# A change to a kernel

A Trainium2 kernel in raw Bass. Each change is traced through the code before it is run; then its result is given, and at the end why.

## The inputs

From the reference program:

~~~python
kernel_name = 'mk_early_fusion_d2_tok_img256_r4_02622d'
~~~

The reference program's inputs, by name, type and shape:

~~~text
x: float32 [8, 3, 64, 64]
txt: float32 [8, 77, 64]
L0_tok_ln1_g: float32 [192]
L0_tok_ln1_b: float32 [192]
L0_tok_W1: float32 [192, 64]
L0_tok_b1: float32 [64]
L0_tok_ln2_g: float32 [64]
L0_tok_ln2_b: float32 [64]
L0_tok_Wp1: float32 [64, 64]
L0_tok_bp1: float32 [64]
L0_tok_lnp_g: float32 [64]
L0_tok_lnp_b: float32 [64]
L0_tok_Wp2: float32 [64, 64]
L0_tok_bp2: float32 [64]
L0_attn_ln_g: float32 [64]
L0_attn_ln_b: float32 [64]
L0_attn_w_qkv: float32 [64, 768]
L0_attn_w_out: float32 [256, 64]
L0_attn_b_out: float32 [64]
L0_attn_res_kernel: float32 [8, 1, 33, 1]
L0_ffn_Wr: float32 [64, 8]
L0_ffn_br: float32 [8]
L0_ffn_ln_g: float32 [8, 64]
L0_ffn_ln_b: float32 [8, 64]
L0_ffn_W1: float32 [8, 64, 256]
L0_ffn_b1: float32 [8, 256]
L0_ffn_W2: float32 [8, 256, 64]
L0_ffn_b2: float32 [8, 64]
L1_attn_e: float32 [4, 512, 64]
L1_attn_p: float32 [512, 64]
L1_attn_ln_scale: float32 [64]
L1_attn_W_q: float32 [8, 64, 64]
L1_attn_W_k: float32 [8, 64, 64]
L1_attn_W_v: float32 [8, 64, 64]
L1_attn_W_o: float32 [64, 512]
L1_attn_gamma: float32 [1, 8, 1, 1]
L1_ffn_sW1: float32 [64, 64]
L1_ffn_sb1: float32 [64]
L1_ffn_sW2: float32 [64, 128]
L1_ffn_sb2: float32 [128]
L1_ffn_sW3: float32 [128, 64]
L1_ffn_sb3: float32 [64]
L1_ffn_eW1: float32 [4, 64, 128]
L1_ffn_eb1: float32 [4, 128]
L1_ffn_eW2: float32 [4, 128, 64]
L1_ffn_eb2: float32 [4, 64]
L1_ffn_eW3: float32 [4, 64, 64]
L1_ffn_eb3: float32 [4, 64]
L1_ffn_gW: float32 [64, 4]
L1_ffn_gb: float32 [4]
~~~

## The kernel

This version passes the check below. Parts that the changes do not touch are left out, as marked.

~~~python
import itertools
from contextlib import ExitStack
import numpy as np
import concourse.bass as bass
from concourse import mybir
F32 = mybir.dt.float32
F32R = mybir.dt.float32r
ALU = mybir.AluOpType
ACT = mybir.ActivationFunctionType
AX = mybir.AxisListType
B = 8
D = 64
# ... lines 13 to 23 left out
BP = B // 2
# ... lines 25 to 34 left out
NP = 270
TT = 90
NT = 3
SW = NL + DH
ITERS = 6
EPS = 1e-5
PF = 192
E0 = 8
EH = 256
# ... lines 44 to 49 left out
C_ID, C_CEN, C_AVG, C_AVP, C_D, C_NS, C_IOTA, C_EPS, C_EPS2, C_DV, C_KW, C_II, C_SEL = (
    0, 128, 256, 384, 512, 603, 635, 643, 644, 645, 646, 648, 712)
C_W = 712 + E0 * 128
def shape_constants():
# ... lines 54 to 66 left out
    c[:, C_EPS2] = EPS * EPS
    c[:, C_DV] = 1.0
    c[0, C_DV] = ROOT
    c[:, C_KW:C_KW + 2] = 1.0
# ... lines 71 to 79 stand in the diff
V_W = 28
W_P1, W_P2, W_QKV, W_S1, W_S2, W_E1, W_Q, W_K, W_VT, W_OT, W_F1 = (
    0, 64, 128, 1664, 1728, 1856, 2368, 2880, 3392, 3904, 4416)
W_W = 4416 + E0 * EH
# ... lines 84 to 87 left out
X_B1, X_SB2, X_EB1, X_EB2, X_GAM, X_GAR, X_BR, X_GB, X_S3, X_E2, X_E3, X_WO, X_F2, X_B2, X_SB3, X_EB3 = (
    0, 16, 17, 21, 23, 31, 33, 41, 45, 109, 365, 621, 749, 1773, 1777, 1778)
X_RB, X_GW = 1780, 1780 + 2 * E0
X_W = X_GW + 2 * E1
LOOP4 = ["d_x", "d_norm", "d_q2", "d_q", "d_k", "d_qa", "d_ka", "d_sq", "d_v", "d_vm", "d_s", "d_cl", "d_e", "d_pv", "d_half", "d_res"]
def program(nc, xpatch, txt, w1, ln1, vec, mat, wide, const, taps, out):
    with ExitStack() as ctx:
        def sb(name, shape, dt=F32):
            return ctx.enter_context(nc.sbuf_tensor(name, shape, dt))
        sems = {}
        def sem(name):
            if name not in sems:
                sems[name] = nc.alloc_semaphore(name=name)
            return sems[name]
# ... lines 102 to 105 left out
        PS = ctx.enter_context(nc.psum_tensor("PS", [128, 8, 512], F32))
        CO = sb("CO", [128, C_W])
        VE = sb("VE", [128, V_W])
        MA = sb("MA", [128, W_Q])
        MF = sb("MF", [128, E0 * EH])
        MQ = sb("MQ", [128, 2 * H * D])
        HALVES = (slice(0, D), slice(D, 128))
        WI = sb("WI", [128, X_W])
        ident = CO[:, C_ID:C_ID + 128]
        NG = sb("NG", [128, H + 2])
        FB1 = sb("FB1", [128, 2 * E0])
        WU = sb("WU", [1, 3])
# ... lines 118 to 124 stand in the diff
        AA = sb("AA", [128, B, H, SW])
        first = ExitStack()
        def fs(name, shape, dt=F32):
            return first.enter_context(nc.sbuf_tensor(name, shape, dt))
        TP = fs("TP", [128, H, T0W + N - T1C])
        HU = fs("HU", [128, BP, U])
# ... lines 131 to 134 left out
        def spin(n, bank=7, low=0):
# ... lines 136 to 152 left out
        def warm(function, n=0):
            nc.scalar.activation(WU[:, n:n + 1], CO[0:1, 0:1], function)
# ... lines 155 to 183 left out
        with nc.Block() as block:
            @block.sync
            def _(sp):
                sp.dma_start(CO[:, C_AVP:C_AVP + 128], const[:, C_AVP:C_AVP + 128]).then_inc(sem("patches"), 16)
                sp.dma_start(XA0[:, :], xpatch[0:128, :]).then_inc(sem("patches"), 16)
                sp.dma_start(XA1[:, :], xpatch[128:PF, :]).then_inc(sem("patches"), 16)
                sp.dma_start(CO[:, 0:C_AVP], const[:, 0:C_AVP]).then_inc(sem("consts"), 16)
                sp.dma_start(CO[:, C_AVP + 128:C_SEL], const[:, C_AVP + 128:C_SEL]).then_inc(sem("consts"), 16)
# ... lines 192 to 194 left out
                sp.dma_start(WI[:, :], wide).then_inc(sem("wides"), 16)
                sp.dma_start(MF[:, :], mat[:, W_F1:W_W]).then_inc(sem("ffn_mats"), 16)
                sp.dma_start(MV[:, :], mat[0:D, W_VT:W_F1]).then_inc(sem("vo_mats"), 16)
                sp.dma_start(TP[:, :, :], taps.rearrange("u (h n) -> u h n", h=H)).then_inc(sem("toeplitz"), 16)
                sp.dma_start(CO[:, C_SEL:C_W], const[:, C_SEL:C_W]).then_inc(sem("selects"), 16)
# ... lines 200 to 208 left out
            def _(act):
# ... lines 210 to 214 left out
                def centred(k, dst, src, rows):
                    act.wait_ge(sem("w_sum"), k + 1)
                    nc.scalar.mul(MN[0:rows, k:k + 1], MN[0:rows, k:k + 1], 1.0 / D).then_inc(sem("w_mean"), 1)
                    act.wait_ge(sem("w_mean"), k + 1)
                    nc.scalar.activation(dst[:, :], src, ACT.Identity, bias=MN[0:rows, k:k + 1]).then_inc(sem("w_cent"), 1)
# ... lines 220 to 234 left out
                nc.scalar.activation(TR[:, :], PS[:, 1, 0:HC], ACT.Sqrt, bias=col(CO, C_EPS)).then_inc(sem("p_std"), 1)
                act.wait_ge(sem("b1_mm"), 1)
                nc.scalar.copy(CB[:, 0:1], PS[:, 3, 0:1]).then_inc(sem("b1"), 1)
# ... lines 238 to 242 left out
                nc.scalar.activation(TR[:, :], PS[:, 4, 0:HC], ACT.Sqrt, bias=col(CO, C_EPS)).then_inc(sem("t2_std"), 1)
# ... lines 244 to 246 left out
                nc.scalar.copy(CB[:, 1:2], PS[:, 6, 0:1]).then_inc(sem("bp1"), 1)
# ... lines 248 to 252 left out
                nc.scalar.activation(TR[:, :], PS[:, 6, 0:HC], ACT.Sqrt, bias=col(CO, C_EPS)).then_inc(sem("tp_std"), 1)
# ... lines 254 to 262 left out
                for n, t in ((1, True), (0, False)):
                    nc.scalar.activation(AI[:, n, :, :], PS[0:TA, 4, 0:12].rearrange("p (c k) -> p c k", c=2), ACT.Sqrt,
                                         scale=1.0 + EPS if t else 1.0,
                                         bias=col(CO, C_EPS2 if t else C_EPS, TA)).then_inc(sem("a_std"), 1)
                for n in (1, 0):
                    act.wait_ge(sem("a_inv"), 2 - n)
                    nc.scalar.copy(AW[:, n, 0, :, :], AI[:, n, 0, :].unsqueeze(2).broadcast_to([TA, 6, D])
# ... lines 270 to 286 left out
                nc.scalar.mul(NG[:, :], WI[:, X_GAM:X_GAM + H + 2], -1.0)
            @block.gpsimd
            def _(pool):
                nc.gpsimd.memset(ZK[:, :].bitcast(F32), 0.0).then_inc(sem("idle_tile"), 1)
                pool.wait_ge(sem("idle_tile"), 1)
                for k, pad in enumerate((HU[:, :, U - 1:U], XAP[:, :, U - 1:U + 1], XAP[:, :, U + NL:UL], HT[:, :, N:NP],
# ... lines 293 to 300 left out
            def _(pe):
                avp = CO[:, C_AVP:C_AVP + 128]
                cen = CO[0:D, C_CEN:C_CEN + D]
# ... lines 304 to 311 left out
                for o, half in enumerate(HALVES):
                    nc.tensor.matmul(PS[half, 2, 0:HC], WGA[:, :], XC0[:, sides[o]], start=True, stop=False)
                for o, half in enumerate(HALVES):
                    last = nc.tensor.matmul(PS[half, 2, 0:HC], WGB[:, :], XC1[:, sides[o]], start=False, stop=True)
                last.then_inc(sem("tok1"), 1)
                pe.wait_ge(sem("p_sq"), 1)
                for o, half in enumerate(HALVES):
                    nc.tensor.matmul(PS[half, 1, 0:HC], avp[:, 0:D], XQ0[:, sides[o]], start=True, stop=False)
                for o, half in enumerate(HALVES):
                    last = nc.tensor.matmul(PS[half, 1, 0:HC], avp[0:D, 0:D], XQ1[:, sides[o]], start=False, stop=True)
                last.then_inc(sem("p_var"), 1)
                pe.wait_ge(sem("consts"), 32)
                for half in HALVES:
                    nc.tensor.matmul(PS[half, 3, 0:1], WCA[:, :], G1A[:, 1:2], start=True, stop=False)
# ... lines 326 to 330 left out
                nc.tensor.matmul(PS[:, 4, 0:HC], CO[:, C_AVG:C_AVG + 128], TQ[:, :], start=True, stop=True).then_inc(sem("t2_var"), 1)
# ... lines 332 to 343 left out
                nc.tensor.matmul(PS[:, 6, 0:HC], CO[:, C_AVG:C_AVG + 128], TQ[:, :], start=True, stop=True).then_inc(sem("tp_var"), 1)
# ... lines 345 to 448 left out
        XM, LSQ, LCE = (within(n, 128, NP) for n in ("XM", "LSQ", "LCE"))
        LSW = within("LSW", TT, D)
        WR = flat[0:TT, places["WR"] - sizes["WR"]:places["WR"]]
# ... lines 452 to 455 left out
        def need(eng, *waits):
            for name, value in waits:
                if value > 0:
                    eng.wait_ge(sem(name), value)
        def tiles(g):
            return slice(g * TT, (g + 1) * TT)
# ... lines 462 to 468 left out
        def logits(p, weights, n, bank=LOGITS):
# ... lines 470 to 489 left out
        def turned(p, n, bank):
            for g in range(NT):
                c = (p * NT + g) * 2 * n
                last = nc.tensor.transpose(PS[0:2 * n, bank, tiles(g)], WR[:, c:c + 2 * n], ident[0:TT, 0:TT])
            return last
        def high_weights(p, n, bank):
            return nc.scalar.copy(WT[0:2 * n, p, :], PS[0:2 * n, bank, 0:NP])
        def low_weights(p, n, bank):
            return nc.vector.tensor_tensor(WT[32:32 + 2 * n, p, :], PS[0:2 * n, bank, 0:NP], WT[0:2 * n, p, :], ALU.subtract)
# ... lines 499 to 545 left out
        def ranked(dve, tag, pairs, bank, part):
# ... lines 547 to 550 left out
            def step(ins, name="_step"):
                nonlocal done
                ins.then_inc(sem(tag + name), 1)
                if name == "_step":
                    done += 1
                    dve.wait_ge(sem(tag + name), done + FIRST_PART * part)
# ... lines 557 to 594 left out
        def norm_act(act, tag, twice):
# ... lines 596 to 599 left out
            for n, t in enumerate(twice):
                roots(LST[:, n, :], PS[0:TT, VARS, 0:KS], t).then_inc(sem(tag + "_rooted"), 1)
# ... lines 602 to 649 left out
        rows = HU[:, :, :].rearrange("p b n -> p (b n)")[:, 0:2 * EH]
# ... lines 651 to 653 left out
        STEPS = 2 * ITERS
# ... lines 655 to 667 left out
        with nc.Block() as block:
            @block.tensor
            def _(pe):
# ... lines 671 to 689 left out
                def scores3(b):
# ... lines 691 to 697 left out
                    for hh in range(2):
                        for r in range(4):
                            rows = slice(32 * r, 32 * r + 32)
# ... lines 701 to 703 left out
                def scores1(b):
# ... lines 705 to 709 left out
                    for hh in range(2):
                        for t in range(2):
                            for r in range(4):
                                rows = slice(32 * r, 32 * r + 32)
# ... lines 714 to 783 left out
                def step(b, it, n):
                    for q in range(2):
                        c0 = NL if n and it == ITERS - 1 else 0
                        if n:
                            pe.wait_ge(sem("f_n"), upto(b, STEPS, 2 * it + q + 1))
                        elif it:
                            pe.wait_ge(sem("f_st"), upto(b, STEPS, 2 * it - 1 + q))
                        else:
                            pe.wait_ge(sem("f_y0"), upto(b, 2, q + 1))
                            if b:
                                pe.wait_ge(sem("f_st"), upto(b - 1, STEPS, STEPS - 1 + q))
# ... lines 795 to 799 left out
                def attend(b, hh):
# ... lines 801 to 806 left out
                    for c, h in heads:
                        nc.tensor.matmul(PS[c:c + 32, TAIL + hh, 0:COPIES * NI], UU[:, b % 2, h, :],
                                         PT[:, b % 2, h, 0:NI].unsqueeze(1).broadcast_to([128, COPIES, NI]),
                                         start=True, stop=False, skip_group_check=True)
                    for c, h in heads:
                        nc.tensor.matmul(PS[c:c + 32, TAIL + hh, COPIES * NI:N], UU[:, b % 2, h, :],
                                         PT[:, b % 2, h, NI:NI + NX], start=False, stop=False, skip_group_check=True)
                    for c, h in heads:
                        nc.tensor.matmul(PS[c:c + 32, TAIL + hh, 0:T0W], VU[:, b % 3, 0, h * DH:(h + 1) * DH],
                                         TP[:, h, 0:T0W], start=False, stop=False, skip_group_check=True)
                    for c, h in heads:
                        last = nc.tensor.matmul(PS[c:c + 32, TAIL + hh, T1C:N], VU[:, b % 3, 1, h * DH:(h + 1) * DH],
                                                TP[:, h, T0W:T0W + N - T1C], start=False, stop=True, skip_group_check=True)
                    last.then_inc(sem("f_o"), 1)
                def out_proj(b):
                    pe.wait_ge(sem("f_oo"), upto(b, 1, 1))
                    for hh in range(2):
                        last = nc.tensor.matmul(PS[hh * D:(hh + 1) * D, TAIL, 0:N], WI[:, X_WO + hh * D:X_WO + (hh + 1) * D],
# ... lines 825 to 840 left out
                def router():
                    pe.wait_ge(sem("d_rooted"), 2)
                    for p in EARLY:
                        pe.wait_ge(sem("d_kept"), p + 1)
                        logits(p, WI[:, X_RB:X_RB + 2 * E0], E0, NORMS).then_inc(sem("d_logit"), 1)
# ... lines 846 to 850 left out
                def body(b):
                    for k in range(STEPS):
# ... lines 853 to 874 left out
                def proj(p, part):
                    if p:
                        pe.wait_ge(sem("n_qk"), 2 * (p - 1) + part + 1)
                    for j in range(2):
                        for o in range(2):
                            w = qkv(o) + (2 * part + j) * 128
                            last = nc.tensor.matmul(PS[:, PROJ[part], (2 * j + o) * KP:(2 * j + o + 1) * KP], MA[:, w:w + 128],
                                                    XAP[:, p, U:UL], start=True, stop=True)
                    last.then_inc(sem("n_proj"), 1)
                def scores(p):
# ... lines 885 to 888 left out
                    for g in range(4):
                        o, hh = divmod(g, 2)
                        for r in range(4):
                            rows = slice(32 * r, 32 * r + 32)
                            last = nc.tensor.matmul(PS[0:KP, SCORES + r, g * KP:(g + 1) * KP], QL[rows, p % 3, hh, o, :],
                                                    QL[rows, p % 3, 2 + hh, o, :], start=True, stop=True)
                    last.then_inc(sem("n_score"), 1)
                def sums(i):
                    pe.wait_ge(sem("n_a"), i + 1)
                    for h in range(H):
                        c = i * H + h
                        last = nc.tensor.matmul(PS[KP:128, SUMS, c // DH * NL:(c // DH + 1) * NL],
                                                SL[:, DH - 1 - c % DH:2 * DH - 1 - c % DH], AA[0:NL, i, h, 0:NL],
                                                start=c == 0, stop=c == B * H - 1, skip_group_check=True)
# ... lines 903 to 954 left out
            def _(act):
# ... lines 956 to 981 left out
                def turned3(b):
                    for t in range(2):
# ... lines 984 to 986 left out
                        nc.scalar.mul(dst, src, CO[0:UT, C_KW + t:C_KW + t + 1]).then_inc(sem("f_p3"), 1)
                def turned1(b):
                    for s in range(2):
                        act.wait_ge(sem("f_t1"), upto(b, 2, s + 1))
                        nc.scalar.copy(PT[0:NL, b % 2, 4 * s:4 * s + 4, :].rearrange("p (k g) n -> p k (g n)", k=2),
                                       PS[0:NL, 2 * s:2 * s + 2, 0:2 * U]).then_inc(sem("f_pt"), 1)
                def attended(b):
# ... lines 994 to 996 left out
                    nc.scalar.copy(OC[:, :, :], PS[:, TAIL:TAIL + 2, 0:N]).then_inc(sem("f_oo"), 1)
                def weighed(b):
                    act.wait_ge(sem("f_wt"), upto(b, 1, 1))
                    nc.scalar.copy(WX[:, :, :], PS[:, bank(b, 0), 0:2 * NL].rearrange("p (k n) -> p k n", k=2)
                                   ).then_inc(sem("f_wx"), 1)
# ... lines 1002 to 1008 stand in the diff
                    if e == 10:
                        act.wait_ge(sem("wvo_mm"), 1)
                        nc.scalar.mul(WH[:, Y_VO:Y_W], PS[:, TAIL + 1, :], VE[:, V_LS:V_LS + 1]).then_inc(sem("wvo_high"), 1)
                    elif e < E0:
# ... lines 1013 to 1020 stand in the diff
                    for q in range(2):
                        act.wait_ge(sem("f_m0"), upto(b, 2, q + 1))
                        both = heads4(PS[0:NL, TAIL + q, 0:4 * SW])
                        nc.scalar.mul(ST[0:NL, b % 2, 4 * q:4 * q + 4, 0:NL], both[:, :, 0:NL], RCK[:, 0:1])
                        nc.scalar.copy(ST[0:NL, b % 2, 4 * q:4 * q + 4, SMALL], both[:, :, SMALL]).then_inc(sem("f_y0"), 1)
                def closed(b):
                    act.wait_ge(sem("f_st"), upto(b, STEPS, STEPS))
                    nc.scalar.mul(UU[0:NL, b % 2, :, :], ST[0:NL, b % 2, :, SMALL], RC[:, 0:1]).then_inc(sem("f_u"), 1)
                def body(b):
                    for it in range(ITERS):
                        c0 = NL if it == ITERS - 1 else 0
                        for q in range(2):
                            if it:
                                act.wait_ge(sem("f_st"), upto(b, STEPS, 2 * it - 1 + q))
                            else:
                                act.wait_ge(sem("f_y0"), upto(b, 2, q + 1))
                                if b:
                                    act.wait_ge(sem("f_td"), upto(b - 1, STEPS, STEPS - 1 + q))
# ... lines 1039 to 1044 left out
                        for k in (2 * it, 2 * it + 1):
                            for piece in PREPARED.get(k, ()) if b == 0 else ():
# ... lines 1047 to 1064 left out
                def rooted(pairs, bank):
                    k = slice(pairs[0] * KT, (pairs[-1] + 1) * KT)
                    act.wait_ge(sem("d_var"), pairs[-1] + 1)
                    for n, twice in enumerate((False, True)):
                        roots(LST[:, n, k], PS[0:TT, bank, k], twice).then_inc(sem("d_rooted"), 1)
# ... lines 1070 to 1074 left out
                def copied(p, part):
                    act.wait_ge(sem("n_proj"), 2 * p + part + 1)
                    src = PS[:, PROJ[part], 0:4 * KP].rearrange("p (j b n) -> p j b n", j=2, b=2)
                    if p == 3:
                        act.wait_ge(sem("n_score"), 1)
                    dst = QL[:, p % 3, 2 * part:2 * part + 2, :, :]
                    if part:
                        nc.scalar.copy(dst, src).then_inc(sem("n_qk"), 1)
# ... lines 1083 to 1131 left out
            def _(pool):
# ... lines 1133 to 1140 left out
                def body(b):
                    for it in range(ITERS):
                        c0 = NL if it == ITERS - 1 else 0
                        for q in range(2):
                            pool.wait_ge(sem("f_sa"), upto(b, STEPS, 2 * it + q + 1))
                            pool.wait_ge(sem("f_n"), upto(b, STEPS, 2 * it + q + 1))
# ... lines 1147 to 1165 left out
                nc.gpsimd.tensor_copy(SL[:, DH - 1:DH], CO[0:NL, C_DV:C_DV + 1]).then_inc(sem("n_slide"), 1)
# ... lines 1167 to 1169 left out
                for k, pad in enumerate(pads):
# ... lines 1171 to 1177 left out
            def _(dve):
# ... lines 1179 to 1209 left out
                def inverse3(b):
# ... lines 1211 to 1213 left out
                    v.tensor_scalar(Z3[:, 2, :], Z3[:, 0, :], CO[0:NL, C_DV:C_DV + 1], None, ALU.mult
# ... lines 1215 to 1230 left out
                def residual(b):
                    own = HX[HALVES[b % 2], b // 2, :]
                    mine = HT[HALVES[b % 2], b // 2, :]
# ... lines 1234 to 1268 left out
                def body(b):
                    for it in range(ITERS):
                        c0 = NL if it == ITERS - 1 else 0
                        for n in range(2):
                            for q in range(2):
                                own = slice(4 * q, 4 * q + 4)
                                if n == 0:
                                    dve.wait_ge(sem("f_m1"), upto(b, STEPS, 2 * it + q + 1))
# ... lines 1277 to 1282 left out
                                else:
                                    dve.wait_ge(sem("f_m2"), upto(b, STEPS, 2 * it + q + 1))
                                    dve.wait_ge(sem("f_td"), upto(b, STEPS, 2 * it + q + 1))
# ... lines 1286 to 1290 left out
                            if b == 0 and k == 3:
                                dve.wait_ge(sem("fb1_mm"), 1)
                                v.tensor_copy(rows, PS[:, TAIL, :]).then_inc(sem("fb1_row"), 1)
                            if b == 0 and k == 5:
                                dve.wait_ge(sem("fb1_col"), 1)
                                v.tensor_tensor(FB1[:, :].rearrange("p (g k) -> p g k", k=4),
                                                PS[:, TAIL, 0:2 * E0].rearrange("p (k g) -> p g k", g=4),
                                                WI[:, X_B1:X_B1 + 2 * E0].rearrange("p (g k) -> p g k", k=4), ALU.add
# ... lines 1299 to 1324 left out
                def summed(i):
# ... lines 1326 to 1340 left out
                    v.tensor_scalar(ZR[:, i % 2, :], z[:, 2, :], CO[0:NL, C_DV:C_DV + 1], None, ALU.mult
# ... lines 1342 to 1364 left out
                v.tensor_scalar(CG[:, :], ident[0:DH, 0:DH], CX[:, 2:3], None, ALU.mult).then_inc(sem("n_diag"), 1)
# ... lines 1366 to 1373 left out
                    body(b)
                residual(B - 1)
                kept(BP - 1, 0)
        phase_over()
# ... lines 1378 to 1383 stand in the diff
        XK = kept.enter_context(nc.sbuf_tensor("XK", [128, NK], F32R))
        KA = kept.enter_context(nc.sbuf_tensor("KA", [128, 2, H, NK], F32))
        S = ExitStack()
        PAIRS = E0 // 2
        STEPS, LAG, HOLD = BP * PAIRS, 2, 4
        GE = ts("GE", [128, HOLD * 4, 2, NP])
        YW = ts("YW", [128, PAIRS, 2, NP])
# ... lines 1391 to 1393 left out
        HIDDEN, OUT, GATE = 0, 4, 6
        def ring(p, j):
            return (2 * E0 * p + j) % (HOLD * 4)
        def after(s, p):
            return s - (PAIRS * p + LAG + 5)
        with nc.Block() as block:
            @block.tensor
            def _(pe):
                def hidden(p, j):
                    n = 2 * E0 * p + j
                    if j == 0 and p in LATE:
# ... lines 1405 to 1433 stand in the diff
                                                start=start, stop=stop)
                    return last
                def own_sum(q):
                    need(pe, ("m_yw", PAIRS * (BP - 1) + q + 1), ("m_g", 2 * E0 * BP))
                    last = halves(0, YW[:, q, :, :], q == 0, q == PAIRS - 1)
                    if q == PAIRS - 1:
                        last.then_inc(sem("f_half"), 1)
                logits(BP - 1, WI[:, X_RB:X_RB + 2 * E0], E0).then_inc(sem("e_logit"), 1)
                for s in range(STEPS + LAG):
                    t = s - LAG
# ... lines 1444 to 1446 left out
                    for p in range(BP - 1):
                        if after(s, p) == 0:
                            need(pe, ("m_s", 3 * (p + 1)), ("m_wb", t))
                            halves(GATE, YA[:, p % 2, :, :], True, True).then_inc(sem("f_half"), 1)
                        if after(s, p) == 1:
                            need(pe, ("f_sum", p + 1), ("m_wb", t))
                            centre(p, GATE).then_inc(sem("f_centred"), 1)
                        if after(s, p) == 2:
                            need(pe, ("f_squared", p + 1), ("m_wb", t))
                            variances(p, GATE + 1, 0).then_inc(sem("f_var"), 1)
                    if s == LAG:
# ... lines 1458 to 1464 stand in the diff
                    if s >= LAG:
                        for p in range(BP - 1):
                            if after(s, p) == 0:
                                need(pe, ("f_sum", p + 1))
                            if after(s, p) == 1:
                                need(pe, ("f_kept", p + 1))
# ... lines 1471 to 1482 stand in the diff
                    need(pe, ("f_widened", p + 1), ("m_g", 2 * E0 * BP))
                    spread(p, 2 + p).then_inc(sem("f_spread"), 1)
                own_sum(PAIRS - 1)
                need(pe, ("f_sum", BP))
                centre(BP - 1, 1).then_inc(sem("f_centred"), 1)
                need(pe, ("f_squared", BP), ("m_wb", STEPS))
                variances(BP - 1, GATE + 1, 0).then_inc(sem("f_var"), 1)
                for p in (2, 3):
                    need(pe, ("f_widened", p + 1), ("m_yw", STEPS))
                    spread(p, 2 + p).then_inc(sem("f_spread"), 1)
            @block.scalar
            def _(act):
                def gelu(p, j):
                    n = 2 * E0 * p + j
                    s = PAIRS * p + j // 4
                    need(act, ("m_h", n + 1), ("m_y", s - HOLD + 1))
                    nc.scalar.activation(GE[:, ring(p, j), :, :], PS[:, HIDDEN + 2 * (j % 2):HIDDEN + 2 * (j % 2) + 2, 0:NP],
                                         ACT.Gelu, bias=FB1[:, j:j + 1]).then_inc(sem("m_g"), 1)
# ... lines 1501 to 1508 left out
                for s in range(STEPS):
                    for p in range(BP - 1):
                        if after(s, p) == 1:
                            need(act, ("f_centred", p + 1))
                            squares(p, GATE).then_inc(sem("f_squared"), 1)
                    for k in range(4):
                        gelu(s // PAIRS, 4 * (s % PAIRS) + k)
                        if s == 0 and k == 1:
                            need(act, ("e_inv", 1))
                            widened(BP - 1, 1).then_inc(sem("e_widened"), 1)
                        if s == 1 and k == 1:
                            need(act, ("e_gap", 1))
# ... lines 1521 to 1528 stand in the diff
                need(act, ("f_centred", 4))
                squares(3, 1).then_inc(sem("f_squared"), 1)
                rescaled((2, 3), 2)
            @block.vector
            def _(dve):
# ... lines 1534 to 1540 left out
                def varied(p):
                    need(dve, ("f_var", p + 1))
                    v.tensor_copy(LV[:, p * KT:(p + 1) * KT], PS[0:TT, GATE + 1, 0:KT]).then_inc(sem("f_lv"), 1)
# ... lines 1544 to 1550 left out
                def gate(t):
                    need(dve, ("m_w", t + 1))
                    v.tensor_copy(WB[:, t % 2, :, :], PS[:, GATE:GATE + 2, 0:NP]).then_inc(sem("m_wb"), 1)
                def weighted(t):
                    p, q = divmod(t, PAIRS)
                    need(dve, ("m_y", t + 1), ("m_wb", t + 1), ("m_s", 3 * (p - 1) + 1 + q // 2 if p else 0))
                    v.scalar_tensor_tensor(out=YW[:, q, :, :], in0=PS[:, OUT:OUT + 2, 0:NP], scalar=WI[:, X_B2 + q:X_B2 + q + 1],
                                           in1=WB[:, t % 2, :, :], op0=ALU.add, op1=ALU.mult).then_inc(sem("m_yw"), 1)
# ... lines 1559 to 1565 left out
                need(dve, ("r_tanh", 1))
                v.scalar_tensor_tensor(out=RT, in0=RD, scalar=0.5, in1=RM[:, 1, :].unsqueeze(2).broadcast_to([TT, KS, E0]),
                                       op0=ALU.mult, op1=ALU.mult).then_inc(sem("r_share"), 1)
                need(dve, ("r_share", 1))
# ... lines 1570 to 1577 stand in the diff
                        if after(s, p) == 0:
                            summed(p, GATE)
                        if after(s, p) == 1:
                            centred(p, GATE)
# ... lines 1582 to 1585 left out
                    if s == STEPS:
# ... lines 1587 to 1590 left out
                centred(3, 1)
                varied(3)
                inverted(2, (2, 3))
                rescaled(2, 4)
# ... lines 1595 to 1602 stand in the diff
                        nc.gpsimd.tensor_tensor(YS[:, o, :, :], YW[:, 2 * o, :, :], YW[:, 2 * o + 1, :, :], ALU.add
                                                ).then_inc(sem("m_s"), 1)
                    need(pool, ("m_s", 3 * p + 2), ("f_half", p - 1))
# ... lines 1606 to 1614 stand in the diff
                        nc.gpsimd.tensor_copy(WH[:, 0:Y_VO], MQ[:, :]).then_inc(sem("wqk"), 1)
                        pool.wait_ge(sem("wqk"), 2)
                        nc.gpsimd.tensor_tensor(WL[:, 0:Y_VO], MQ[:, :], WH[:, 0:Y_VO], ALU.subtract).then_inc(sem("wqk"), 1)
                        pool.wait_ge(sem("wqk"), 3)
# ... lines 1619 to 1629 left out
        PAIRS = H // 2
        VT0, VT1, VLAST = PAIRS, PAIRS + 1, PAIRS + 2
# ... lines 1632 to 1640 left out
        with nc.Block() as block:
# ... lines 1642 to 1648 left out
            def _(pool):
                pool.wait_ge(sem("d_started"), 1)
                def batch(i, o):
                    a = o % 2
                    need(pool, ("d_v", atb("d_v", i, o, 3, 0)), ("d_q2", atb("d_q2", i, o, PAIRS, 0)))
                    x = XM[HALVES[o], i, 0:N]
                    high, low = XK[HALVES[o], 0:N], XK[HALVES[1 - o], 0:N]
# ... lines 1656 to 1658 left out
                    for p in range(PAIRS):
                        need(pool, ("d_qa", atb("d_qa", i, o, PAIRS, p + 1)), ("d_x", atb("d_x", i, o, 1, 1)))
# ... lines 1661 to 1666 left out
            def _(pe):
                def split_product(out_, y, m, x, swap=False):
                    for k, w in enumerate((WH, WL)):
# ... lines 1670 to 1672 left out
                def norms(i, o, p):
# ... lines 1674 to 1676 left out
                    for t in range(2):
                        c = NP + t * H + 2 * p
                        nc.tensor.matmul(PS[:, bank, c:c + 2], SQ[:, p, t * 128:(t + 1) * 128], CO[:, C_NS:C_NS + 2],
                                         start=True, stop=True)
                def last_norms(i, o):
                    bank = 7 * (o % 2)
                    for h in range(H):
                        r, c = h % 4, NP + 2 * H + h // 4
                        last = nc.tensor.matmul(PS[32 * r:32 * r + 32, bank, c:c + 1],
                                                SQ[:, h // 2, 256:288], CO[:, C_NS + h % 2:C_NS + h % 2 + 1],
                                                start=True, stop=True)
                    last.then_inc(sem("d_norm"), 1)
                def front(i, o, s):
                    if s < PAIRS:
                        if s == 0:
                            need(pe, ("d_x", atb("d_x", i, o, 1, 1)), ("d_vm", atb("d_vm", i, o, 4, 0)))
                        else:
                            need(pe, ("d_qa", atb("d_qa", i, o, PAIRS, s)))
                        split_product(PS[:, 5, 0:NP], Y_Q + s * 128, 128, XK[:, 0:NP]).then_inc(sem("d_q"), 1)
                        if s:
                            need(pe, ("d_sq", atb("d_sq", i, o, PAIRS, s)))
# ... lines 1698 to 1700 left out
                    elif s == VT0:
                        need(pe, ("d_qa", atb("d_qa", i, o, PAIRS, PAIRS)))
                        split_product(PS[:, 5, :], Y_VO, H * D, XK[:, 0:128], True).then_inc(sem("d_v"), 1)
                    elif s == VT1:
                        need(pe, ("d_sq", atb("d_sq", i, o, PAIRS, PAIRS)))
                        split_product(PS[:, 6, :], Y_VO, H * D, XK[:, 128:256], True).then_inc(sem("d_v"), 1)
                        norms(i, o, PAIRS - 1)
# ... lines 1708 to 1711 left out
                def scores(i, o, u):
                    a = o % 2
                    if u == 0:
                        need(pe, ("d_ka", atb("d_ka", i, o, PAIRS, PAIRS)), ("d_q2", atb("d_q2", i, o, PAIRS, PAIRS)))
# ... lines 1716 to 1736 left out
                def body(i, o, ahead):
                    for k, group in enumerate(GROUPS):
# ... lines 1739 to 1754 left out
            def _(act):
                def front(i, o, s):
                    a = o % 2
                    if s >= PAIRS:
                        return
                    need(act, ("d_q", atb("d_q", i, o, PAIRS, s + 1)))
                    for k in range(2):
                        half = PS[k * D:(k + 1) * D, 5, 0:NP]
                        last = nc.scalar.mul(QR[0:D, a, 2 * s + k, :], half, -2.0)
                    last.then_inc(sem("d_qa"), 1)
                    need(act, ("d_ka", atb("d_ka", i, o, PAIRS, s + 1)))
# ... lines 1766 to 1776 left out
                def body(i, o, ahead):
                    for k, group in enumerate(GROUPS):
# ... lines 1779 to 1789 left out
                for s in range(PAIRS + 1):
# ... lines 1791 to 1795 left out
            def _(dve):
                v = nc.vector
                def front(i, o, s):
                    a = o % 2
                    if s < PAIRS:
                        need(dve, ("d_k", atb("d_k", i, o, PAIRS, s + 1)))
# ... lines 1802 to 1867 left out
        for use in ORDER:
# ... lines 1869 to 1876 left out
        with nc.Block() as block:
            @block.sync
            def _(sp):
                for p in range(BP):
                    need(sp, emptied("final", p))
                    for o in range(2):
                        sp.dma_start(out[2 * p + o:2 * p + o + 1, 0:2 * TT, :].rearrange("b (t p) d -> p (b t) d", p=TT),
                                     OS[:, p, o, 0:2, :]).then_inc(sem("g_put"), 16)
                        sp.dma_start(out[2 * p + o:2 * p + o + 1, 2 * TT:N, :].rearrange("b p d -> p (b d)"),
                                     OS[0:N - 2 * TT, p, o, 2, :]).then_inc(sem("g_put"), 16)
# ... lines 1887 to 2011 left out
            def _(act):
                def first(p, e):
                    need(act, filled(f"first{e}", p))
                    bank = banks(f"first{e}", p)
                    nc.scalar.activation(H1[:, p, e, :, :], PS[:, bank:bank + 2, 0:NP], ACT.Relu,
                                         bias=WI[:, X_EB1 + e:X_EB1 + e + 1]).then_inc(sem("g_act"), 1)
# ... lines 2018 to 2021 left out
                def second(p):
                    need(act, filled("second0", p))
                    bank = banks("second0", p)
                    nc.scalar.activation(H2[:, p % 2, 0, :, :], PS[:, bank:bank + 2, 0:NP], ACT.Relu,
                                         bias=WI[:, X_EB2:X_EB2 + 1]).then_inc(sem("g_act"), 1)
                def gate(p, q):
# ... lines 2028 to 2031 left out
                    nc.scalar.copy(GB[:, p % 2, q, :, :], PS[:, bank:bank + 2, 0:NP]).then_inc(sem("g_act"), 1)
# ... lines 2033 to 2037 left out
                def shared2(p):
                    need(act, filled("shared2", p))
                    bank = banks("shared2", p)
                    nc.scalar.activation(S2[:, p, :, :], PS[:, bank:bank + 2, 0:NP], ACT.Relu,
                                         bias=WI[:, X_SB2:X_SB2 + 1]).then_inc(sem("g_act"), 1)
# ... lines 2043 to 2068 left out
                for k in range(2):
                    need(act, filled("turn", k))
                    for m in range(2):
                        high_weights(2 * k + m, E1, banks("turn", k) + m).then_inc(sem("k_high"), 1)
# ... lines 2073 to 2132 left out
def kernel(**inputs):
# ... lines 2134 to 2152 left out
    rows = lambda r: np.broadcast_to(r[None, :], (128, r.shape[0]))
# ... lines 2154 to 2186 left out
~~~

## The check

Each version is built for the chip and then run in the instruction-level simulator with its race detector on. The run must end, and the outputs must be finite and agree with the reference within bounds. A version can fail by a data race, a semaphore race, a deadlock, NaN or inf, wrong values, a read of memory that it has not written, or a refusal by the build. The simulator fills memory that was never written with NaN and refuses most reads of bytes that still belong to an earlier tile.

## Change 1, to the kernel above

~~~diff
--- before.py
+++ after.py
@@ -71,9 +71,11 @@
     c[:NI, C_KW] = COPIES
     c[:D, C_II:C_II + D] = np.eye(D)
     c[D:, C_II:C_II + D] = np.eye(D)
-    for e in range(2 * E0):
+    for e in range(E0):
         for row in (e, 32 + e):
             c[row, C_SEL + e * D:C_SEL + (e + 1) * D] = 1.0
+        for row in (e, D + e):
+            c[row, C_SEL + (E0 + e) * D:C_SEL + (E0 + e + 1) * D] = 1.0
     return c
 V_B1, V_G2, V_B2, V_BP1, V_GP, V_BP, V_BP2, V_GA, V_BA, V_BO, V_LS, V_SB1 = range(12)
 V_FG, V_FB = 12, 20
@@ -118,7 +120,7 @@
         ZK = sb("ZK", [128, 512], F32R)
         WH = sb("WH", [128, Y_W], F32R)
         WL = sb("WL", [128, Y_W], F32R)
-        SEL = sb("SEL", [128, E0 * 128], F32R)
+        SEL = sb("SEL", [128, E0 * D], F32R)
         RC = sb("RC", [NL, 1])
         RCK = sb("RCK", [NL, 1])
         HT = sb("HT", [128, B // 2, NP])
@@ -1002,7 +1004,7 @@
                 NORM = {}
                 FRONT = {0: query, 2: exps3, 6: lambda b: exps1(b, 0), 7: lambda b: exps1(b, 1), 8: turned3, 9: weighed}
                 FIRST = {1: query, 4: exps3, 7: lambda b: exps1(b, 0), 8: lambda b: exps1(b, 1), 9: turned3, 10: weighed}
-                PREPARED = {1: (8,), 3: (9,), 4: (0, 10), 7: (1,), 8: (2,), 9: (3, 4), 10: (5,), 11: (6, 7)}
+                PREPARED = {1: (8,), 4: (0, 10), 7: (1,), 8: (2,), 9: (3, 4), 10: (5,), 11: (6, 7)}
                 def prepared(e):
                     if e == 0:
                         act.wait_ge(sem("fb1_mm"), 1)
@@ -1013,8 +1015,7 @@
                         own = slice(e * EH, (e + 1) * EH)
                         nc.scalar.mul(MF[:, own], MF[:, own], VE[:, V_FG + e:V_FG + e + 1])
                     else:
-                        half = (e - E0) * E0 * D
-                        nc.scalar.copy(SEL[:, half:half + E0 * D], CO[:, C_SEL + half:C_SEL + half + E0 * D])
+                        nc.scalar.copy(SEL[:, :], CO[:, C_SEL:C_SEL + E0 * D])
                 def opened(b):
                     if b > 1:
                         act.wait_ge(sem("f_u"), upto(b - 2, 1, 1))
@@ -1378,6 +1379,7 @@
         S.close()
         first.close()
         WT = sb("WT", [128, BP, NP], F32R)
+        WG = sb("WG", [128, BP, NP])
         NK = 288
         RING = 4
         kept = ExitStack()
@@ -1405,29 +1407,52 @@
                         pe.wait_ge(sem("e_done"), 1)
                     need(pe, ("m_g", n - 1))
                     for o, half in enumerate(HALVES):
-                        last = nc.tensor.matmul(PS[:, HIDDEN + 2 * (j % 2) + o, 0:NP], MF[half, j * 128:(j + 1) * 128],
-                                                XM[half, p, :], start=True, stop=True)
+                        for c in range(2):
+                            w = j * 128 + c * D
+                            last = nc.tensor.matmul(PS[c * D:(c + 1) * D, HIDDEN + 2 * (j % 2) + o, 0:NP], MF[half, w:w + D],
+                                                    XM[half, p, :], start=True, stop=True)
                     last.then_inc(sem("m_h"), 1)
                 def weights(s, t):
                     p, q = divmod(t, PAIRS)
-                    need(pe, ("m_wb", t), ("r_low", BP))
-                    for o in range(2):
-                        r = 4 * o + q
-                        last = nc.tensor.matmul(PS[:, GATE + o, 0:NP], SEL[:, r * 128:(r + 1) * 128], WT[:, p, :],
-                                                start=True, stop=True)
+                    need(pe, ("m_wb", t), ("r_high", BP), ("r_low", BP))
+                    for o, half in enumerate(HALVES):
+                        for c in range(2):
+                            w = C_SEL + (E0 + 2 * q + c) * D
+                            last = nc.tensor.matmul(PS[c * D:(c + 1) * D, GATE + o, 0:NP], CO[half, w:w + D], WG[half, p, :],
+                                                    start=True, stop=True)
                     last.then_inc(sem("m_w"), 1)
-                def outputs(t, o):
+                def outputs(t, part):
                     p, q = divmod(t, PAIRS)
-                    if o == 0:
+                    if part == 0:
                         need(pe, ("m_yw", t), ("m_g", 2 * E0 * p + 4 * q + 4))
                     for k in range(2):
-                        for c in range(2):
-                            g = 4 * q + 2 * c + k
-                            last = nc.tensor.matmul(PS[c * D:(c + 1) * D, OUT + o, 0:NP],
-                                                    WI[:, X_F2 + g * D:X_F2 + (g + 1) * D], GE[:, ring(p, g), o, :],
-                                                    start=k == 0, stop=k == 1)
-                    if o == 1:
+                        for o in range(2):
+                            rows = HALVES[(o + part) % 2]
+                            for c in range(2):
+                                g = 4 * q + 2 * c + k
+                                last = nc.tensor.matmul(PS[c * D:(c + 1) * D, OUT + o, 0:NP],
+                                                        WI[rows, X_F2 + g * D:X_F2 + (g + 1) * D], GE[rows, ring(p, g), o, :],
+                                                        start=part == k == 0, stop=part == k == 1, skip_group_check=True)
+                    if part == 1:
                         last.then_inc(sem("m_y"), 1)
+                def last_outputs(t):
+                    p, q = divmod(t, PAIRS)
+                    need(pe, ("m_yw", t), ("m_g", 2 * E0 * p + 4 * q + 4))
+                    for k in range(2):
+                        for o in range(2):
+                            for c in range(2):
+                                g = 4 * q + 2 * c + k
+                                last = nc.tensor.matmul(PS[c * D:(c + 1) * D, OUT + o, 0:NP],
+                                                        WI[:, X_F2 + g * D:X_F2 + (g + 1) * D], GE[:, ring(p, g), o, :],
+                                                        start=k == 0, stop=k == 1, skip_group_check=True)
+                    last.then_inc(sem("m_y"), 1)
+                def both_turned(p, bank):
+                    for o in range(2):
+                        for g in range(NT):
+                            c = ((p * NT + g) * 2 + o) * E0
+                            last = nc.tensor.matmul(PS[o * D:o * D + E0, bank, tiles(g)], WR[:, c:c + E0], ident[0:TT, 0:TT],
+                                                    start=True, stop=True, skip_group_check=True)
+                    return last
                 def halves(bank, src, start, stop):
                     for o in range(2):
                         last = nc.tensor.matmul(PS[o * D:(o + 1) * D, bank, 0:NP], CO[:, C_II:C_II + D], src[:, o, :],
@@ -1458,7 +1483,7 @@
                         pe.wait_ge(sem("r_w"), 1)
                         pe.wait_ge(sem("e_done"), 1)
                         for p in range(BP):
-                            turned(p, E0, 4 + p).then_inc(sem("r_turned"), 1)
+                            both_turned(p, 4 + p).then_inc(sem("r_turned"), 1)
                     if s < STEPS:
                         for k in range(2):
                             hidden(s // PAIRS, 4 * (s % PAIRS) + k)
@@ -1471,12 +1496,15 @@
                             if after(s, p) == 2:
                                 need(pe, ("f_lv", p + 1))
                         weights(s, t)
-                        outputs(t, 0)
+                        if s < STEPS:
+                            outputs(t, 0)
+                        else:
+                            last_outputs(t)
                     if s < STEPS:
                         for k in range(2, 4):
                             hidden(s // PAIRS, 4 * (s % PAIRS) + k)
-                    if s >= LAG:
-                        outputs(t, 1)
+                        if s >= LAG:
+                            outputs(t, 1)
                 for q in range(PAIRS - 1):
                     own_sum(q)
                 for p in range(2):
@@ -1521,8 +1549,8 @@
                             nc.scalar.activation(RM[:, 1, :], RM[:, 0, :], ACT.Tanh, scale=0.5).then_inc(sem("r_tanh"), 1)
                     if s == LAG - 1:
                         for p in range(BP):
-                            need(act, ("r_turned", p + 1), ("clear", 1))
-                            high_weights(p, E0, 4 + p).then_inc(sem("r_high"), 1)
+                            need(act, ("r_turned", p + 1), ("clear", 2))
+                            nc.scalar.copy(WG[0:E0, p, :], PS[0:E0, 4 + p, 0:NP]).then_inc(sem("r_high"), 1)
                 need(act, ("f_centred", 3))
                 squares(2, GATE).then_inc(sem("f_squared"), 1)
                 rescaled((0, 1), 1)
@@ -1570,8 +1598,8 @@
                 v.scalar_tensor_tensor(out=WR.rearrange("p (k n) -> p k n", n=E0), in0=R1, scalar=0.5, in1=RT,
                                        op0=ALU.mult, op1=ALU.add).then_inc(sem("r_w"), 1)
                 for p in range(BP):
-                    need(dve, ("r_high", p + 1))
-                    low_weights(p, E0, 4 + p).then_inc(sem("r_low"), 1)
+                    need(dve, ("r_turned", p + 1), ("clear", 2), ("r_high", p + 1))
+                    v.tensor_copy(WG[D:D + E0, p, :], PS[D:D + E0, 4 + p, 0:NP]).then_inc(sem("r_low"), 1)
                 for t in range(STEPS):
                     s = t + LAG
                     for p in range(BP - 1):
@@ -1595,8 +1623,9 @@
                 rescaled(3, 5)
             @block.gpsimd
             def _(pool):
+                nc.gpsimd.memset(WG[:, :, :], 0.0).then_inc(sem("clear"), 1)
                 nc.gpsimd.memset(WT[:, :, :].bitcast(F32), 0.0).then_inc(sem("clear"), 1)
-                pool.wait_ge(sem("clear"), 1)
+                pool.wait_ge(sem("clear"), 2)
                 for p in range(BP - 1):
                     for o in range(2):
                         need(pool, ("m_s", 3 * p + o), ("m_yw", PAIRS * p + 2 * o + 2))
@@ -1606,9 +1635,9 @@
                     nc.gpsimd.tensor_tensor(YA[:, p % 2, :, :], YS[:, 0, :, :], YS[:, 1, :, :], ALU.add).then_inc(sem("m_s"), 1)
                     if p == 0:
                         nc.gpsimd.memset(XK[:, :].bitcast(F32), 0.0).then_inc(sem("clear"), 1)
-                        pool.wait_ge(sem("clear"), 2)
+                        pool.wait_ge(sem("clear"), 3)
                         nc.gpsimd.memset(KA[D:128, :, :, :], 0.25).then_inc(sem("clear"), 1)
-                        pool.wait_ge(sem("clear"), 3)
+                        pool.wait_ge(sem("clear"), 4)
                     if p == 1:
                         nc.gpsimd.tensor_scalar(MQ[:, :], MQ[:, :], VE[:, V_LS:V_LS + 1], None, ALU.mult).then_inc(sem("wqk"), 1)
                         pool.wait_ge(sem("wqk"), 1)
~~~

### Trace

1. The hunks, in order.
 - `shape_constants`: the `C_SEL` block (1024 columns of CO) is refilled. Blocks 0-7 use rows e and 32+e; blocks 8-15 use rows e and 64+e.
 - SEL shrinks from 1024 to 512 columns.
 - `PREPARED` loses `3: (9,)`, and piece 8 copies 512 columns in one go.
 - WG [128, 4, 270] F32 is new.
 - PE: `hidden` and `weights` become 64-column tiles, and `outputs` is split into two row halves; `last_outputs` and `both_turned` are new. Banks 0-3, 4-5 and 6-7; semaphores m_h, m_w, m_y, r_turned.
 - PE loop: `both_turned` replaces `turned`, and part 1 moves under `s < STEPS`.
 - ACT: r_high now copies to WG rows 0-7.
 - DVE: r_low now copies to WG rows 64-71.
 - Pool: one more memset, and the clear values rise by one.

2. Constants. The last block starts at `C_SEL + (E0 + 7) * D` = C_SEL + 960 and ends at C_SEL + 1024 = C_W, so it stays in bounds. Column block 8+e has ones at rows e and 64+e. The selects DMA still loads `CO[:, C_SEL:C_W]`.

3. SEL. Does a later reader need columns 512-1023? `weights` no longer reads SEL. The remaining user is the final phase, which selects among E1 experts. X_EB1 spans 17 to 21 and X_E2 spans 256 columns, so E1 = 4. Two images times four experts times 64 columns is 512. Those blocks keep the rows e and 32+e of the high and low layout, so their content is unchanged. The final reader's lines are left out, but the needed width matches.

4. PREPARED. Piece 8 falls through `e == 10` and `e < E0` (8 < 8 is false) to the copy, 512 columns into 512. Piece 9 carried no increment, so no count is lost. The wait for selects is in left-out lines; piece 8 came first and already needed it. PE reads CO's select columns in a later Block, after ACT has read the same DMA's bytes, with `phase_over()` between.

5. Space. WG adds 4*270*4 = 4320 bytes and SEL returns 2048, so 2272 net from this phase on. WG is allocated after `first.close()`, which freed TP, HU and others. The total cannot be formed from the printed lines, so a refusal stays a residual risk.

6. `both_turned`. For p=0, g=0, o=1 the column is 8; for p=3, g=2, o=1 it is ((11)*2+1)*8 = 184, ending at 192 = 24*8, the width implied by BP*NT*2*E0. Old `turned` used a width of 16 with image o at offset 8*o, so the layout agrees. The operands are WR [90, 8] stationary and ident [90, 90] moving, giving [8, 90] at partition 0 or 64. This is the product WR.T @ I, the transpose. Each start=True clears bits in its bank and quadrant. Does that spoil the tiles already written? The Trainium skill's PSUM page says only bits are cleared, not data, and none of these tiles accumulates further. The two images lie in quadrants 0 and 2. Closed.

7. WG's writers. Pool's first instruction is `memset(WG[:, :, :], 0.0)`, incrementing clear to 1; the WT memset makes it 2. ACT waits `("r_turned", p + 1), ("clear", 2)`, and value 2 needs both memsets, because the third increment is issued only after pool passes its own `pool.wait_ge(sem("clear"), 2)`. DVE waits the same plus r_high p+1, so ACT's read of bank 4+p at rows 0-7 and DVE's read at rows 64-71 are ordered. Partition starts 0 and 64 match between source and destination, and both tiles are F32. GpSimd touches SBUF only.

8. The clear chain: WG 1, WT 2, XK 3, KA 4. Pool waits 2 before its loop, 3 after XK and 4 after KA; each wait equals the increments issued so far. No other printed wait names clear. WT still receives zeros for the final phase; its rows 0-7 and 32-39 are rewritten there with E1 = 4.

9. `weights`. For q=3, c=1, w = C_SEL + 15*64, which ends at C_W. For o=0, rows 0-63 of CO select row e = 2q+c of WG; for o=1, rows 64-127 select row 64+e. Output rows c*64 carry expert 2q+c, which is the pair order the old 128-column SEL block gave. The other rows of WG are zeros, so no NaN enters. The wait on `("r_high", BP), ("r_low", BP)` covers both writers, and ACT and DVE have themselves waited for the memset. CO and WG are both F32, so no rounded-operand question arises.

10. Banks after the transposes. At s=2 the four transposes fill banks 4-7, then hidden uses 0-3. `weights(2, 0)` overwrites banks 6 and 7 only after all r_high and r_low, and `outputs(0, 0)` into 4 and 5 follows it on PE. Does this wait deadlock? ACT reaches r_high after step 1's gelus, with m_g = 8. PE's hidden n=8 and n=9 need m_g of 7 and 8, and r_turned was issued before them. DVE needs only r_turned, clear and r_high. Closed.

11. `hidden`. For j=15, c=1, w = 15*128+64 = 1984, ending at 2048 = E0*EH. The output rows c*64 receive columns w to w+63 of MF, the same values as one 128-column product. o=0 and o=1 use different row halves and different banks.

12. `outputs`. `start=part == k == 0` is a chained comparison: true only for part 0, k 0. Stop is true only for part 1, k 1. Per bank OUT+o and half c, four matmuls accumulate: part 0 contracts one half of the 128 rows for k=0 and 1, part 1 the other half. For o=0 the halves are 0 then 1; for o=1, 1 then 0. The sum is the full contraction of both k. The start of c=1 clears quadrants 2-3 only, so c=0's bits survive. WI and GE use the same `rows`, so row tiles match.

13. Row tiles sharing a bank. Part 0 writes bank 4 from rows 0-63 and part 1 from rows 64-127, with no semaphore between. The TensorE page says matmuls start and complete in program order, but the PSUM page says different row tiles may not access one bank at once. Within each part a bank sees one row half only. Between the parts stand `hidden` for k=2 and 3, eight matmuls of 270 columns on both halves, into banks 0-3. Part 1's first matmul starts after hidden has streamed again through rows 0-63, behind part 0's matmuls there. Where no hidden remains, `last_outputs` uses all 128 rows at once. So overlap is kept apart by streaming order rather than by a wait; it is the weakest link, yet it closes on program order.

14. Counts of m_y. STEPS = 4*4 = 16 and LAG = 2. s=2 to 15 issue part 0 and part 1 with one increment each (t=0 to 13); s=16 and 17 call `last_outputs` (t=14, 15). The total is 16. `weighted(15)` waits m_y 16. Part 0 waits `("m_yw", t)` before touching either OUT bank, so DVE has finished with t-1. GE is released through m_y, which follows part 1, the last reader. For t=5, m_g ≥ 24 covers gelus 20-23.

15. Neighbours on GATE: `halves`, `centre` and `variances` still precede `weights` behind the f_sum, f_kept and f_lv waits. After the loop, `own_sum` uses bank 0 after m_g 64. Nothing altered.

16. Weighing. Indices, counts, initial zeros and the accumulation flags all agree. The riskiest new access is part 1's write into bank OUT from the other row half, closed by the two `hidden` calls between the parts and by `last_outputs` at the tail. The riskiest new read, PE's use of all WG rows, is closed by `need(pe, ("m_wb", t), ("r_high", BP), ("r_low", BP))` behind clear 2. Space remains unsummed. The forecast is a pass.

Verdict before the run: it passes the check (chance of passing: 82 in 100).

### Result

The version failed with a data race.

~~~text
PsumBankConflict: PSUM bank conflict (core 0): PE WRITE(PS) and the earlier PE WRITE(PS) both use PSUM bank 4, partitions 0-31, and nothing orders them: the earlier instruction is PE instruction #2181 and engine PE is only synchronized with PE instructions through #2172. PSUM collision: two Tensor Engine matmuls from different row tiles (stationary operands at SBUF partitions 0 and 64, tiling mode 64x64) write the same PSUM bank quadrant (partitions 0-63 and 0-63) without ordering. The PE array runs different row tiles of one tiling mode concurrently; on trn2 this is NRT error 1004 (PSUM_COLLISION) at 4 or more fp32 columns per matmul and silently wrong sums at 1-2 columns.
Prior Instruction I-4862 :  PE Matmult out=[dt.float32@PS_set+2048:[[4096, 64], [1, 270]]] in=[dt.float32@GE_set+540:[[8640, 64], [1, 270]], dt.float32@WI_set+813:[[1804, 64], [1, 64]]] start_tensor_calc=False stop_tensor_calc=False tile_size=(64, 64) tile_position=(0, 0) 
Current Instruction I-4876 :  PE Matmult out=[dt.float32@PS_set+2048:[[4096, 64], [1, 270]]] in=[dt.float32@GE_set+552960:[[8640, 64], [1, 270]], dt.float32@WI_set+116205:[[1804, 64], [1, 64]]] start_tensor_calc=False stop_tensor_calc=False tile_size=(64, 64) tile_position=(64, 0) 
Prior Instruction Traceback:
  File
~~~

## Trying a fix

Step 13 raised this hazard but closed it on program order. The message, cut off at its traceback, names bank 4 (OUT, o=0). Instruction #2181 read GE at element 540, ring slot 1, from partition 0: part 0, k=1, c=0. The current one reads GE at 552960 = 64*8640, slot 0, partition 64: part 1, k=0, c=0. The change's `rows = HALVES[(o + part) % 2]` moves the row tile. Between them `hidden` for k=3 only waits for the gelu of k=1, issued before part 0, which fits "through #2172". One repair is to make PE wait for part 0's completion. `m_h` already counts a later PE matmul: step s=t+LAG reaches 4*s+3 after `hidden` k=2, behind part 0. Waiting there needs no new semaphore and keeps the split. `hidden` and `weights` keep one row half per bank.

~~~diff
--- before.py
+++ after.py
@@ -1426,4 +1426,6 @@
                     if part == 0:
                         need(pe, ("m_yw", t), ("m_g", 2 * E0 * p + 4 * q + 4))
+                    else:
+                        need(pe, ("m_h", 4 * (t + LAG) + 3))
                     for k in range(2):
                         for o in range(2):
~~~

Part 1 now starts after the m_h increment of hidden k=2, which completes behind every part 0 matmul. For t=0 the value is 11, for t=13 it is 63, both issued already, so no deadlock arises. The uncounted k=3 increment follows the counted ones on PE. Part 0 of the next t is held by m_yw. Risk remains in faults this stop hid: the final SEL reader, space, or values in the later phases. Chance of passing: 86 in 100.

The patched version passed the check.

The run confirms that PE's wait on `m_h` orders part 0 before part 1 in the simulator; the patched version was not run on a chip. The patch cures the fault and keeps the row split. It asks for slightly more order than the rule needs: the completion of `hidden` k=2 is now awaited too, although part 0's alone was required. No other printed place needs the same mend.

## Why change 1 failed

The deciding rule is on the Trainium skill's PSUM page: different row tiles may not access one bank at once, and software must synchronize them. Before the change each of these matmuls contracted all 128 rows, so no second row tile existed. The skill measured this kind of collision as error 1004 at four or more columns; a chip is exposed whenever the two overlap, and whether the `hidden` matmuls always prevent that is not run.

The trace in hindsight. Step 13 went wrong. It reached the exact place, cited the PSUM rule, and then closed it: "overlap is kept apart by streaming order rather than by a wait; it is the weakest link, yet it closes on program order." Program order of starts and completions was taken as a guarantee between row tiles, although the TensorE page describes row tiles running concurrently. The printed code already showed `need(pe, ("m_yw", t), ...)` only under `if part == 0:` and an increment only under `if part == 1:`. The patched version adds the missing wait under `else:`.

Step 16 repeated the false closure, naming the two `hidden` calls as what closes the access. Step 13's count of eight `hidden` matmuls is right: two calls, two halves, two column tiles. Step 12's accumulation flags, step 14's sixteen increments of `m_y` and step 5's 2272 bytes also hold.

To carry over. When TensorE matmuls from different row tiles of one tiling mode write one PSUM bank and quadrant, as when a full-height contraction is split, look for a wait or an explicit drain that covers the earlier tile's completion before the later tile's write; intervening matmuls into other banks are neither.
